# A change to a kernel

A Trainium2 kernel in raw Bass. Each change is traced through the code before it is run; then its result is given, and at the end why.

## The inputs

From the reference program:

~~~python
kernel_name = 'mk_decoder_preln_d2_seqx_r8_73dbb5'
~~~

The reference program's inputs, by name, type and shape:

~~~text
x: float32 [16, 56, 256]
ctx_2048: float32 [16, 1500, 256]
mask_BxSx4224_bf0: bool [16, 56, 528]
L0_attn_W_qkv: float32 [8192, 256]
L0_attn_W_z: float32 [4096, 256]
L0_attn_W_b: float32 [32, 256]
L0_attn_W_a: float32 [32, 256]
L0_attn_conv_w: float32 [8192, 4]
L0_attn_dt_bias: float32 [32]
L0_attn_A_log: float32 [32]
L0_attn_norm_w: float32 [128]
L0_attn_W_out: float32 [256, 4096]
L0_xattn_wq: float32 [256, 256]
L0_xattn_wk: float32 [256, 256]
L0_xattn_wv: float32 [256, 256]
L0_xattn_wo: float32 [256, 256]
L0_ffn_gate_w: float32 [8, 256]
L0_ffn_w1: float32 [8, 512, 256]
L0_ffn_w2: float32 [8, 256, 512]
L0_ffn_w3: float32 [8, 512, 256]
L1_attn_Wq: float32 [256, 256]
L1_attn_bq: float32 [256]
L1_attn_Wk: float32 [128, 256]
L1_attn_bk: float32 [128]
L1_attn_Wv: float32 [128, 256]
L1_attn_bv: float32 [128]
L1_attn_Wo: float32 [256, 256]
L1_attn_bo: float32 [256]
L1_attn_rand_matrix: float32 [8, 16]
L1_xattn_Wq: float32 [256, 2048]
L1_xattn_Wk: float32 [256, 512]
L1_xattn_Wv: float32 [256, 512]
L1_xattn_Wo: float32 [2048, 256]
L1_xattn_q_norm_w: float32 [128]
L1_xattn_k_norm_w: float32 [128]
L1_ffn_W_r: float32 [8, 256]
L1_ffn_b_r: float32 [8]
L1_ffn_W1: float32 [1024, 256]
L1_ffn_b1: float32 [1024]
L1_ffn_W2: float32 [256, 1024]
L1_ffn_b2: float32 [256]
L1_ffn_A1: float32 [8, 8, 256]
L1_ffn_B1: float32 [8, 1024, 8]
L1_ffn_A2: float32 [8, 8, 1024]
L1_ffn_B2: float32 [8, 256, 8]
~~~

## The kernel

This version passes the check below. Parts that the changes do not touch are left out, as marked.

~~~python
from collections import namedtuple
from contextlib import ExitStack
import numpy as np
import concourse.bass as bass
from concourse import mybir
F32 = mybir.dt.float32
F32R = mybir.dt.float32r
ALU = mybir.AluOpType
ACT = mybir.ActivationFunctionType
AX = mybir.AxisListType
BATCH, SEQ, HID = 16, 56, 256
PAIRS = BATCH // 2
PT = 2 * SEQ
TOK = BATCH * SEQ
HALF = TOK // 2
# ... lines 16 to 19 left out
NK, DK, NV, KC = 16, 128, 32, 4
# ... lines 21 to 24 left out
SYS = PAIRS * GV
UNITS = PAIRS * GV // 4
BLK = SEQ // 2
# ... lines 28 to 36 left out
AH, AHKV, AD = 16, 8, 16
AF = AD // 2
QKH = AH + AHKV
# ... lines 40 to 44 left out
def sb(nc, ctx, name, shape, dt=F32):
    return ctx.enter_context(nc.sbuf_tensor(f"{name}_sb", list(shape), dt))
# ... lines 47 to 52 left out
def sems(nc, ctx, tag, names, pairs="", slots=""):
# ... lines 54 to 58 left out
def load_constants(nc, k, t):
    with ExitStack() as ctx:
# ... lines 61 to 68 left out
        def _(pool):
            nc.gpsimd.memset(k.ones[:], 1.0).then_inc(s.filled, 1)
            nc.gpsimd.memset(k.minus_half[:], -0.5).then_inc(s.filled, 1)
            nc.gpsimd.memset(k.half[:], 0.5).then_inc(s.filled, 1)
# ... lines 73 to 76 left out
        s = sems(nc, ctx, "end", "stored")
# ... lines 78 to 82 left out
def layernorm(nc, k, tag, loads, early=(), keep=None):
    with ExitStack() as ctx:
# ... lines 85 to 93 left out
        def _(sp):
            for dst, src in loads:
                sp.dma_start(dst, src).then_inc(s.loaded, 16)
            for dst, src, landed in early:
                sp.dma_start(dst, src).then_inc(landed, 16)
            sp.wait_ge(s.loaded, 16 * len(loads))
        @block.vector
        def _(dve):
# ... lines 102 to 112 left out
            for b in (1, 3):
                dve.wait_ge(s.turned, b + 1)
                nc.vector.tensor_copy(k.xnT[:, b % CC, (b // CC) * HALF:(b // CC + 1) * HALF],
                                      ps[:, b, 0:HALF]).then_inc(s.copied, 1)
# ... lines 117 to 131 left out
        def _(act):
            for b in (0, 2):
                act.wait_ge(s.turned, b + 1)
                nc.scalar.copy(k.xnT[:, b % CC, (b // CC) * HALF:(b // CC + 1) * HALF],
                               ps[:, b, 0:HALF]).then_inc(s.copied, 1)
# ... lines 137 to 139 left out
def gdn_gates(nc, k, t, gdn):
    with ExitStack() as ctx:
# ... lines 142 to 157 left out
        block = ctx.enter_context(nc.Block())
        psv = ps[0:PT, 0, :].rearrange("q (p n) -> q p n", p=PAIRS)
        @block.tensor
        def _(pe):
            for p in range(PAIRS):
                for c in range(CC):
                    last = nc.tensor.matmul(psv[:, p, :], k.xnT[:, c, p * PT:(p + 1) * PT], wba[:, c, :],
                                            start=(c == 0), stop=(c == CC - 1))
            last.then_inc(s.product, 1)
        @block.scalar
        def _(act):
            act.wait_ge(s.product, 1)
            nc.scalar.activation(exp_b[:], psv[:, :, 0:NV], ACT.Exp, scale=-1.0).then_inc(s.expb, 1)
            nc.scalar.activation(rate[:], rows[:, NV:2 * NV], ACT.Exp).then_inc(s.rate, 1)
            act.wait_ge(s.absa, 1)
            nc.scalar.activation(exp_a[:], absa[:], ACT.Exp, scale=-1.0).then_inc(s.expa, 1)
            act.wait_ge(s.expa, 1)
            nc.scalar.activation(ln_a[:], exp_a[:], ACT.Ln, bias=1.0).then_inc(s.lna, 1)
        @block.vector
        def _(dve):
            dve.wait_ge(s.expb, 1)
            nc.vector.tensor_tensor(a[:], psv[:, :, NV:2 * NV],
                                    rows[:, 0:NV].unsqueeze(1).broadcast_to([PT, PAIRS, NV]), ALU.add)\
                .then_inc(s.a_ready, 1)
            dve.wait_ge(s.a_ready, 1)
            nc.vector.scalar_tensor_tensor(out=absa[:], in0=a[:], scalar=-1.0, in1=a[:],
                                           op0=ALU.mult, op1=ALU.max).then_inc(s.absa, 1)
            dve.wait_ge(s.expb, 1)
            nc.vector.tensor_scalar_add(onep[:], exp_b[:], 1.0).then_inc(s.onep, 1)
            dve.wait_ge(s.onep, 1)
            nc.vector.reciprocal(k.beta[:], onep[:]).then_inc(s.done, 1)
            dve.wait_ge(s.lna, 1)
            nc.vector.scalar_tensor_tensor(out=dt[:], in0=a[:], scalar=0.0, in1=ln_a[:],
                                           op0=ALU.max, op1=ALU.add).then_inc(s.dt_ready, 1)
            dve.wait_ge(s.dt_ready, 1)
            dve.wait_ge(s.rate, 1)
            nc.vector.scalar_tensor_tensor(out=k.logdecay[:], in0=dt[:], scalar=-1.0,
                                           in1=rate[:].unsqueeze(1).broadcast_to([PT, PAIRS, NV]),
                                           op0=ALU.mult, op1=ALU.mult).then_inc(s.done, 1)
            dve.wait_ge(s.done, 2)
def gdn_project(nc, k, t, grp, s, ctx):
# ... lines 199 to 205 stand in the diff
    nk = sb(nc, ctx, "gp_nk", [PT, PAIRS])
    proj = pb(nc, ctx, "gp_proj", 4)
    psk = pb(nc, ctx, "gp_psk", 2)
    psv = pb(nc, ctx, "gp_psv", 2)
    block = ctx.enter_context(nc.Block())
    wt = [w[j][:, 0:4 * CC * 128].rearrange("c (i k n) -> c i k n", i=4, k=CC) for j in range(2)]
    wc = [w[j][:, 4 * CC * 128:].rearrange("c (i k) -> c i k", i=4) for j in range(2)]
    STEPS = 4 * (KC - 2)
    def heads():
        for h in range(GK + 1):
            yield (h if h < GK else None), (h - 1 if h else None), grp * GK + h
    @block.sync
    def _(sp):
        for h in range(1, GK):
            if h >= 2:
                sp.wait_ge(s.conv_done, 4 * (grp * GK + h - 1))
            sp.dma_start(w[h % 2][:], t["gdn_w"][grp * GK + h]).then_inc(s.w_in[h % 2], 16)
    @block.tensor
    def _(pe):
# ... lines 225 to 231 stand in the diff
                                        start=(c == 0), stop=(c == CC - 1))
            last.then_inc(s.projected, 1)
        def norms(h, n, which):
            pe.wait_ge(s.squared, 2 * n + which + 1)
            pe.wait_ge(s.v_done, 4 * n)
            for p in range(PAIRS):
                last = nc.tensor.matmul(psv[0:PT, 1, which * PAIRS + p:which * PAIRS + p + 1],
                                        sq[:, which, p * PT:(p + 1) * PT], k.ones[:, 0:1],
                                        start=True, stop=True)
            if which == 1:
                last.then_inc(s.ssq, 1)
        def products(h, n, quads):
            for gp in quads:
                pe.wait_ge(s.gm_done, 4 * n + (gp - 1 if gp >= 2 else 0))
                for e in range(2):
                    p = 2 * gp + e
                    last = nc.tensor.matmul(psk[0:PT, gp % 2, e * 2 * PT:(e + 1) * 2 * PT],
                                            conv[:, h % 2, 0, p * PT:(p + 1) * PT],
                                            conv[:, h % 2, 0:2, p * PT:(p + 1) * PT], start=True, stop=True)
                last.then_inc(s.kq_done, 1)
        def turn_values(h, n, tiles):
            for q in tiles:
                pe.wait_ge(s.conv_done, 4 * n + 3 + q // 2)
                if q == 1:
                    pe.wait_ge(s.nsq_ready, n + 1)
                pe.wait_ge(s.v_done, 4 * n + (q - 1 if q >= 2 else 0))
                for e in range(HPAIRS):
                    p = (q % 2) * HPAIRS + e
                    last = nc.tensor.transpose(psv[0:PT, q % 2, e * 128:(e + 1) * 128],
                                               conv[:, h % 2, 2 + q // 2, p * PT:(p + 1) * PT], k.ident[:])
                last.then_inc(s.v_turned[h % 2], 1)
        for new, old, n in heads():
            for part in range(4):
                for e in range(2):
                    if new is not None:
                        project(new, n, 2 * part + e)
                    if old is not None and part == 0:
                        norms(old, n - 1, e)
                if old is not None:
                    if part < 2:
                        products(old, n - 1, (2 * part, 2 * part + 1))
                    else:
                        turn_values(old, n - 1, (2 * part - 4, 2 * part - 3))
    @block.scalar
    def _(act):
        for h in range(GK):
            n = grp * GK + h
            if h >= 2:
                act.wait_ge(s.kq_done, 4 * (n - 1))
# ... lines 281 to 306 stand in the diff
            dve.wait_ge(s.roots, 2 * n)
            nc.vector.tensor_scalar_max(nsq[:], psv[0:PT, 1, 0:2 * PAIRS].rearrange("q (w p) -> q w p", w=2),
                                        1e-24).then_inc(s.nsq_ready, 1)
            dve.wait_ge(s.nsq_ready, n + 1)
            nc.vector.reciprocal(k.rnk2[:, h, :], nsq[:, 0, :]).then_inc(s.rnk2, 1)
        def mask(h, n, quads):
            for gp in quads:
                dve.wait_ge(s.kq_done, 4 * n + gp + 1)
                nc.vector.tensor_tensor(k.gmtt[:, h * PAIRS * 2 * PT:(h + 1) * PAIRS * 2 * PT]
                                        .rearrange("q (p w) -> q p w", p=PAIRS)[:, 2 * gp:2 * gp + 2, :],
                                        psk[0:PT, gp % 2, 0:4 * PT].rearrange("q (e w) -> q e w", e=2),
                                        k.kqmask[:].unsqueeze(1).broadcast_to([PT, 2, 2 * PT]),
                                        ALU.mult).then_inc(s.gm_done, 1)
        def values(h, n, tiles):
            dve.wait_ge(s.roots, 2 * n + 2)
            for q in tiles:
                dve.wait_ge(s.v_turned[h % 2], 4 * (grp * 2 + h // 2) + q + 1)
                nc.vector.tensor_tensor(k.v[:, h * VPK + q // 2, (q % 2) * HPAIRS:(q % 2 + 1) * HPAIRS, :],
# ... lines 325 to 332 stand in the diff
                    if part == 0:
                        norms(old, n - 1)
                    if part < 2:
                        mask(old, n - 1, (2 * part, 2 * part + 1))
                    else:
                        values(old, n - 1, (2 * part - 4, 2 * part - 3))
                if new is not None:
                    convolve(new, n, part)
    @block.gpsimd
    def _(pool):
        for new, old, n in heads():
            if old is not None:
                pool.wait_ge(s.nsq_ready, n)
                pool.wait_ge(s.v_done, 4 * (n - 1))
                nc.gpsimd.tensor_tensor(nk[:], nsq[:, 0, :], k.half[0:PT, 0:PAIRS], ALU.pow).then_inc(s.roots, 1)
                nc.gpsimd.tensor_tensor(k.rnq[:, old, :], nsq[:, 1, :], k.minus_half[0:PT, 0:PAIRS],
                                        ALU.pow).then_inc(s.roots, 1)
            if new is not None:
                pool.wait_ge(s.ssq, n)
                for which in range(2):
                    pool.wait_ge(s.conv_done, 4 * n + which + 1)
                    nc.gpsimd.tensor_tensor(sq[:, which, :], conv[:, new % 2, which, :], conv[:, new % 2, which, :],
                                            ALU.mult).then_inc(s.squared, 1)
class ContextValues:
    SLOTS = 3
    def __init__(self, nc, k, t, s, ctx, tag, ps, first, tiles_before):
        self.nc, self.k, self.t, self.s, self.ps = nc, k, t, s, ps
        self.first, self.first_piece, self.before = *first, tiles_before
        self.w = sb(nc, ctx, f"{tag}_wv", [128, CC, XKV * XD])
        self.raw = sb(nc, ctx, f"{tag}_vraw", [128, self.SLOTS, CC, 256])
        self.stage = sb(nc, ctx, f"{tag}_vstage", [128, 2, XKV * XD])
    def load_weights(self, sp):
        sp.dma_start(self.w[:], self.t["x_wv"]).then_inc(self.s.v_w, 16)
    def load(self, act, y):
        if y >= self.SLOTS:
            act.wait_ge(self.s.v_ps, self.before + 2 * (y - self.SLOTS + 1))
        act.dma_start(self.raw[:, y % self.SLOTS], self.t["c_pieces"][self.first_piece + y]).then_inc(self.s.v_raw[y % self.SLOTS], 16)
    def product(self, pe, x, uses_before):
        y = x // 2
        slot = y % self.SLOTS
        if x % 2 == 0:
# ... lines 374 to 376 left out
        for c in range(CC):
            last = self.nc.tensor.matmul(self.ps[:, x % 2, :], self.raw[:, slot, c, x % 2 * KT:x % 2 * KT + 128],
                                         self.w[:, c, :], start=(c == 0), stop=(c == CC - 1))
        last.then_inc(self.s.v_ps, 1)
    def evict(self, act, x, tiles):
# ... lines 382 to 384 left out
        self.nc.scalar.copy(self.stage[:, x % 2, :], self.ps[:, x % 2, :]).then_inc(self.s.v_staged, 1)
# ... lines 386 to 393 left out
def gdn_systems_and_solve(nc, k, t, grp, s, ctx):
# ... lines 395 to 398 left out
    prod = sb(nc, ctx, "gv_prod", [2 * SYS, 2, BLK, BLK])
# ... lines 400 to 412 left out
    def return_systems(eng, half):
        eng.wait_ge(s.t_out[half], 16 * (grp + 1))
        eng.wait_ge(s.zeroed, grp + 1)
        for b in range(2):
            r0 = half * SEQ + b * BLK
            eng.dma_start(k.tt[r0:r0 + BLK, :, r0:r0 + BLK],
                          k.scratch_t[half, b].rearrange("m r c -> r m c")).then_inc(s.t_in, 16)
    @block.sync
    def _(sp):
# ... lines 422 to 424 left out
        for part in range(4):
# ... lines 426 to 428 left out
            for half in range(2):
                for b in range(2):
                    r0 = half * SEQ + b * BLK
                    sp.dma_start(k.scratch_a[half, b, m].rearrange("m r c -> r m c"),
                                 k.apt[r0:r0 + BLK, 0, m, r0:r0 + BLK]).then_inc(s.a_out, 16)
        sp.wait_ge(s.a_out, 256 * (grp + 1))
        for half in range(2):
            sp.dma_start(flat(asys[half * SYS:(half + 1) * SYS]),
                         k.scratch_a[half].rearrange("b m r c -> m b (r c)")).then_inc(s.a_in, 16)
        sp.wait_ge(s.z, upto(PAIRS - 1))
        sp.dma_start(wz, t["gdn_wz"][grp][:, :, 512:1024]).then_inc(s.wz_in, 16)
        sp.wait_ge(s.solved, (BLK - 1) * (grp + 1))
        for half in range(2):
            sp.dma_start(k.scratch_t[half].rearrange("b m r c -> m b (r c)"),
                         flat(tsys[half * SYS:(half + 1) * SYS])).then_inc(s.t_out[half], 16)
        return_systems(sp, 0)
    @block.gpsimd
    def _(pool):
# ... lines 447 to 452 left out
        nc.gpsimd.memset(tsys[:], 0.0).then_inc(s.t_zero, 1)
        pool.wait_ge(s.t_zero, 2 * grp + 1)
# ... lines 455 to 457 left out
        nc.gpsimd.tensor_tensor(flat(tsys[:])[:, :, 0:BLK * BLK:BLK + 1], ones, ones, ALU.mult).then_inc(s.t_zero, 1)
        nc.gpsimd.memset(k.gmtt[:], 0.0).then_inc(s.zeroed, 1)
        made.finish(pool, TILES)
        pool.wait_ge(s.t_in, 64 * (grp + 1))
    @block.tensor
    def _(pe):
# ... lines 464 to 472 left out
        for q in range(2):
            pe.wait_ge(s.wz_in, 32 * grp + 16 * (q + 1))
            for p in range(PAIRS):
# ... lines 476 to 478 left out
                for c in range(CC):
                    last = nc.tensor.matmul(ps[0:PT, u % 2, :], k.xnT[:, c, p * PT:(p + 1) * PT], wz[:, c, :],
# ... lines 481 to 485 left out
    def _(act):
        for y in range(made.SLOTS):
            made.load(act, y)
        act.wait_ge(s.lead, 3 * grp + 2)
# ... lines 490 to 505 left out
    def _(dve):
        nc.vector.memset(dec[0][:, :, 0:1], 1.0).then_inc(s.lead, 1)
        nc.vector.memset(dec[1][:, :, 0:1], 1.0).then_inc(s.lead, 1)
        nc.vector.tensor_tensor(cs[:].rearrange("q p (h e) -> q p h e", e=VPK),
                                k.beta[:, :, bass.ds(grp * GV, GV)].rearrange("q p (h e) -> q p h e", e=VPK),
                                k.rnk2[:].rearrange("q h p -> q p h").unsqueeze(3)
                                .broadcast_to([PT, PAIRS, GK, VPK]), ALU.mult).then_inc(s.lead, 1)
        with dve.Fori(0, PAIRS) as p:
            for j in range(2):
                dve.wait_ge(s.lead, 3 * grp + 3)
# ... lines 516 to 526 left out
        dve.wait_ge(s.a_in, 32 * (grp + 1))
        nc.vector.tensor_copy(aturn, asys[:].rearrange("m b j c -> m b c j")).then_inc(s.a_turned, 1)
        dve.wait_ge(s.t_zero, 2 * grp + 2)
        dve.wait_ge(s.a_turned, grp + 1)
        for c in range(1, BLK):
            if c > 1:
                dve.wait_ge(s.solved, (BLK - 1) * grp + c - 1)
            nc.vector.tensor_tensor(prod[:, :, 0:c, 0:c], tsys[:, :, 0:c, 0:c],
                                    aturn[:, :, c, 0:c].unsqueeze(2).broadcast_to([2 * SYS, 2, c, c]),
                                    ALU.mult).then_inc(s.prod, 1)
            dve.wait_ge(s.prod, (BLK - 1) * grp + c)
            nc.vector.tensor_reduce(tsys[:, :, 0:c, c], prod[:, :, 0:c, 0:c], AX.X, ALU.add)\
                .then_inc(s.solved, 1)
def gdn_output(nc, k, t, grp, s, ctx):
# ... lines 541 to 633 left out
    def _(act):
        for i in range(UNITS + 6):
            u = i
            if u < UNITS:
# ... lines 638 to 640 left out
                nc.scalar.copy(y[:, u % 3, :], ps[0:PT, Y[u % 2], :]).then_inc(s.y_ready, 1)
# ... lines 642 to 646 left out
            if u == 0:
                act.wait_ge(s.wo_in, 16 * grp + 16)
                nc.scalar.mul(wo[:], wo[:], k.normw[:]).then_inc(s.wo_scaled, 1)
            u = i - 5
            if 0 <= u < UNITS:
# ... lines 652 to 654 left out
                nc.scalar.copy(ogT[:, u % 2, :], ps[:, T, 0:4 * PT]).then_inc(s.ogT, 1)
# ... lines 656 to 684 left out
            if 0 <= u < UNITS:
                dve.wait_ge(s.osq, upto(u))
                dve.wait_ge(s.mean, upto(u - 1))
                nc.vector.tensor_reduce(ssq[:], quad(osq[:]), AX.X, ALU.add).then_inc(s.ssq_o, 1)
                dve.wait_ge(s.ogn, upto(u - 1))
                nc.vector.tensor_tensor(og[:], ps[0:PT, O, :], k.gate[:, u, :], ALU.mult).then_inc(s.og, 1)
            u = i - 6
            if 0 <= u < UNITS and u % 2:
                p = u // 2
                dve.wait_ge(s.out, upto(u))
                nc.vector.tensor_tensor(k.x[:, p, :], k.x[:, p, :], ps[0:PT, OUT, 0:HID], ALU.add)\
                    .then_inc(s.added, 1)
    @block.gpsimd
    def _(pool):
        pool.wait_ge(s.rq, 2 * grp + 2)
        for i in range(UNITS + 6):
            u = i - 3
            if 0 <= u < UNITS:
                p, q, m = unit(u)
                pool.wait_ge(s.ssq_o, upto(u))
                nc.gpsimd.tensor_tensor(mean[:], ssq[:], rq2[:, p, q * 4:q * 4 + 4], ALU.mult).then_inc(s.mean, 1)
                pool.wait_ge(s.mean, upto(u))
                nc.gpsimd.tensor_tensor(eps[:], mean[:], k.eps6[0:PT, 0:4], ALU.add).then_inc(s.eps, 1)
                pool.wait_ge(s.eps, upto(u))
                nc.gpsimd.tensor_tensor(root[:], eps[:], k.minus_half[0:PT, 0:4], ALU.pow).then_inc(s.root, 1)
                pool.wait_ge(s.root, upto(u))
                nc.gpsimd.tensor_tensor(fac[:], root[:], rq[:, p, q * 4:q * 4 + 4], ALU.mult).then_inc(s.fac, 1)
                pool.wait_ge(s.fac, upto(u))
                pool.wait_ge(s.og, upto(u))
                pool.wait_ge(s.turned, upto(u - 1))
                nc.gpsimd.tensor_tensor(quad(ogn[:]), quad(og[:]), fac[:].unsqueeze(2).broadcast_to([PT, 4, 128]),
                                        ALU.mult).then_inc(s.ogn, 1)
        pool.wait_ge(s.w_in[0], 32 * grp + 48)
def gated_delta_rule(nc, k, t):
    with ExitStack() as ctx:
        k.beta = sb(nc, ctx, "beta", [PT, PAIRS, NV])
        k.logdecay = sb(nc, ctx, "logdecay", [PT, PAIRS, NV])
        k.after = sb(nc, ctx, "after", [PT, PT])
        k.upto = sb(nc, ctx, "upto", [PT, PT])
        k.kqmask = sb(nc, ctx, "kqmask", [PT, 2 * PT])
# ... lines 725 to 731 stand in the diff
        k.v = sb(nc, ctx, "values", [PT, GV, PAIRS, 128])
        k.gmtt = sb(nc, ctx, "gmtt", [PT, GK * PAIRS * 2 * PT])
        k.tt = k.gmtt[:].rearrange("q (m w) -> q m w", w=PT)
        k.apt = sb(nc, ctx, "apt", [PT, 2, SYS, PT])
        k.rnk2 = sb(nc, ctx, "rnk2", [PT, GK, PAIRS])
        k.rnq = sb(nc, ctx, "rnq", [PT, GK, PAIRS])
        k.scratch_a = nc.dram_tensor("scratch_a", [2, 2, SYS, BLK, BLK], F32, kind="Internal").ap()
        k.scratch_t = nc.dram_tensor("scratch_t", [2, 2, SYS, BLK, BLK], F32, kind="Internal").ap()
        with nc.Fori(0, GROUPS) as grp:
            with ExitStack() as inner:
                gdn_project(nc, k, t, grp, s, inner)
            with ExitStack() as both:
                k.gate = sb(nc, both, "gates", [PT, UNITS, 512])
                for part in (gdn_systems_and_solve, gdn_output):
                    with ExitStack() as inner:
                        part(nc, k, t, grp, s, inner)
def context_loads(k, t, p):
    for e in range(2):
        yield k.kvT[:, p % 2, e], t["c_ctxT"][2 * p + e][:, :, 0:CTX], k.ca.t_in[p % 2]
    for e in range(2):
        yield k.kv[:, p % 2, e], t["c_ctx"][2 * p + e], k.ca.n_in[p % 2]
def context_projections(nc, k, t):
    with ExitStack() as ctx:
        wq = sb(nc, ctx, "cp_wq", [128, CC, HID])
        wk = sb(nc, ctx, "cp_wk", [128, CC, HID])
        wv = sb(nc, ctx, "cp_wv", [128, CC, HID])
        layernorm(nc, k, "ln1", [(wq[:], t["c_wq"]), (wk[:], t["c_wk"]), (wv[:], t["c_wv"]), (k.wo[:], t["c_wo"])],
                  early=[load for p in range(2) for load in context_loads(k, t, p)])
        ps = pb(nc, ctx, "cp_ps", 8)
        s = sems(nc, ctx, "cp", "product even odd padded")
        block = ctx.enter_context(nc.Block())
        @block.gpsimd
        def _(pool):
            nc.gpsimd.memset(k.qP[:, :, :, SEQ:], 0.0).then_inc(s.padded, 1)
            pool.wait_ge(s.padded, 1)
        @block.tensor
        def _(pe):
            for n in range(16):
                if n >= 8:
                    pe.wait_ge((s.even, s.odd)[n % 2], (n - 8) // 2 + 1)
                if n < 8:
                    w, f, half = (wq, wk)[n // 4], n // 2 % 2, n % 2
                    for c in range(CC):
                        last = nc.tensor.matmul(ps[:, n, 0:HALF], w[:, c, f * 128:(f + 1) * 128],
                                                k.xnT[:, c, half * HALF:(half + 1) * HALF],
                                                start=(c == 0), stop=(c == CC - 1))
                else:
                    for e in range(2):
                        b = 2 * (n - 8) + e
                        for c in range(CC):
                            last = nc.tensor.matmul(ps[0:SEQ, n % 8, e * HID:(e + 1) * HID],
                                                    k.xnT[:, c, b * SEQ:(b + 1) * SEQ], wv[:, c, :],
                                                    start=(c == 0), stop=(c == CC - 1))
                last.then_inc(s.product, 1)
        def evacuate(eng, n, copy, scaled):
            eng.wait_ge(s.product, n + 1)
            done = (s.even, s.odd)[n % 2]
            if n < 4:
                f, half = n // 2, n % 2
                scaled(k.qP[:, f, half * PAIRS:(half + 1) * PAIRS, 0:SEQ],
                       ps[:, n, 0:HALF].rearrange("d (b n) -> d b n", n=SEQ), 1 / 16).then_inc(done, 1)
            elif n < 8:
                copy(k.knT[:, n // 2 % 2, n % 2 * HALF:(n % 2 + 1) * HALF], ps[:, n, 0:HALF]).then_inc(done, 1)
            else:
                copy(k.vnew[:, 2 * (n - 8):2 * (n - 8) + 2, :].rearrange("q b d -> q (b d)"),
                     ps[0:SEQ, n % 8, :]).then_inc(done, 1)
        @block.scalar
        def _(act):
            for n in range(0, 16, 2):
                evacuate(act, n, nc.scalar.copy, nc.scalar.mul)
# ... lines 802 to 805 left out
def context_softmax(nc, k, t):
    KEYS = CTX + SEQ
# ... lines 808 to 811 left out
    with ExitStack() as ctx:
# ... lines 813 to 829 left out
        def _(sp):
            for p in range(2, PAIRS):
                loads = list(context_loads(k, t, p))
                sp.wait_ge(s.scored, p - 1)
                for dst, src, landed in loads[0:2]:
                    sp.dma_start(dst, src).then_inc(landed, 16)
                sp.wait_ge(s.pv, p - 1)
                for dst, src, landed in loads[2:4]:
                    sp.dma_start(dst, src).then_inc(landed, 16)
        @block.tensor
        def _(pe):
            def scores(p, spans):
                if 0 in spans:
                    pe.wait_ge(k.ca.t_in[p % 2], 32 * (p // 2) + 32)
# ... lines 844 to 850 left out
                if 3 in spans:
                    for c in range(CC):
                        for e in range(2):
                            b = 2 * p + e
                            last = nc.tensor.matmul(ps_s[e * 64:(e + 1) * 64, 3, SPAN - SEQ:SPAN], k.qP[:, c, b, :],
                                                    k.knT[:, c, b * SEQ:(b + 1) * SEQ],
                                                    start=(c == 0), stop=(c == CC - 1))
                    last.then_inc(s.scored, 1)
            def turn_probs(p, rounds):
                for r in rounds:
# ... lines 861 to 863 left out
                    for i in range(r * QT, min(r * QT + QT, NT)):
                        n = KT if i < NKT else SEQ
# ... lines 866 to 868 left out
            def values(p):
# ... lines 870 to 873 left out
                for i in range(NT):
                    for e in range(2):
                        n = KT if i < NKT else SEQ
# ... lines 877 to 908 left out
        def copy_probs(eng, copy, p, r, copied):
            tiles = range(r * QT, min(r * QT + QT, NT))
            n = KT if tiles[0] < NKT else SEQ
            eng.wait_ge(s.turned, 4 * p + r + 1)
            copy(pT[0:n, tiles[0]:tiles[-1] + 1, :].rearrange("q i n -> q (i n)"),
                 ps_t[0:n, r % 2, 0:len(tiles) * 128]).then_inc(copied, 1)
        @block.scalar
        def _(act):
            for i in range(PAIRS + 1):
                new, old, older = present(i)
                if old is not None:
                    for r in (0, 2):
                        copy_probs(act, nc.scalar.copy, old, r, s.act_copied)
# ... lines 922 to 929 left out
        def _(dve):
            for i in range(PAIRS + 2):
# ... lines 932 to 934 left out
                if older is not None:
                    dve.wait_ge(s.o_turned, older + 1)
                    nc.vector.tensor_copy(oT[:].rearrange("d c (e n) -> d c e n", e=2),
                                          ps_x[:, 0, 0:HID].rearrange("d (c e n) -> d c e n", c=CC, e=2)[:, :, :, 0:SEQ])\
# ... lines 939 to 978 left out
def context_attention(nc, k, t):
    with ExitStack() as ctx:
        k.qP = sb(nc, ctx, "ca_qP", [128, CC, BATCH, 64])
        k.knT = sb(nc, ctx, "ca_knT", [128, CC, TOK])
        k.vnew = sb(nc, ctx, "ca_vnew", [SEQ, BATCH, HID])
# ... lines 984 to 986 left out
        k.ca = sems(nc, ctx, "ca", "", pairs="t_in n_in")
        context_projections(nc, k, t)
        context_softmax(nc, k, t)
def route(nc, k, tag, norm_tag, weight, bias, experts=8, loads=(), awaited=None,
          pool_work=None, act_work=None, keep=None):
    N = PAIRS * experts
    with ExitStack() as ctx:
# ... lines 994 to 1002 left out
        more = sb(nc, ctx, f"{tag}_more", [PT, N, experts])
        same = sb(nc, ctx, f"{tag}_same", [PT, N, experts])
        tie = sb(nc, ctx, f"{tag}_tie", [PT, N, experts])
        before = sb(nc, ctx, f"{tag}_before", [PT, N, experts])
# ... lines 1007 to 1017 left out
        def _(sp):
            for dst, src, loaded in loads:
                sp.dma_start(dst, src).then_inc(loaded, 16)
# ... lines 1021 to 1025 left out
        def _(pe):
            for p in range(PAIRS):
                for c in range(CC):
                    last = nc.tensor.matmul(ps[0:PT, 0, p * experts:(p + 1) * experts],
                                            k.xnT[:, c, p * PT:(p + 1) * PT], w[:, c, :],
# ... lines 1031 to 1039 left out
        def _(dve):
# ... lines 1041 to 1047 left out
            raw = ps[0:PT, 0, 0:N].rearrange("q (p e) -> q p e", p=PAIRS)
            if bias is None:
                step(nc.vector.tensor_copy(logit[:], raw))
            else:
                step(nc.vector.tensor_tensor(logit[:], raw, brow[:].unsqueeze(1)
# ... lines 1053 to 1076 left out
def routed_experts(nc, k, t, s, plan):
# ... lines 1078 to 1082 left out
    with ExitStack() as ctx:
# ... lines 1084 to 1087 left out
        before = sb(nc, ctx, "es_before", [128, E0, E0])
        first = sb(nc, ctx, "es_first", [128, E0])
        end = sb(nc, ctx, "es_end", [128, E0])
# ... lines 1091 to 1189 left out
        def _(act):
# ... lines 1191 to 1194 left out
            for n in range(ETILES + 1):
# ... lines 1196 to 1202 left out
                if 0 <= i < ETILES:
# ... lines 1204 to 1206 left out
                    nc.scalar.copy(res[:, i % 3, :], down[:, i % 2, 0:HID]).then_inc(s.evicted, 1)
# ... lines 1208 to 1317 left out
def routed_swiglu(nc, k, t):
    with ExitStack() as ctx:
# ... lines 1320 to 1334 left out
        def second_copy(act):
            nc.scalar.copy(k.xn[:, 1, :, 0:HID], k.xn[:, 0, :, 0:HID]).then_inc(s.copied, 1)
            act.wait_ge(s.plan_in, 16)
            nc.scalar.copy(k.xn[:, :, :, HID], ids).then_inc(s.copied, 1)
# ... lines 1339 to 1343 left out
def feature_products(nc, k, t):
# ... lines 1345 to 1350 left out
    with ExitStack() as ctx:
# ... lines 1352 to 1369 left out
        layernorm(nc, k, "ln3", [(dst[:], t[name]) for dst, name in (
# ... lines 1371 to 1377 left out
        def _(sp):
            for dst, name in ((k.wo, "f_wo"), (k.bo, "f_bo")):
                sp.dma_start(dst[:], t[name]).then_inc(s.loaded, 16)
# ... lines 1381 to 1383 left out
        def _(pe):
            for p in range(PAIRS):
                for c in range(CC):
                    last = nc.tensor.matmul(ps[0:PT, p, :], k.xnT[:, c, p * PT:(p + 1) * PT], w[:, c, :],
# ... lines 1388 to 1414 left out
        def _(act):
# ... lines 1416 to 1421 left out
            for p in range(PAIRS):
# ... lines 1423 to 1425 left out
                nc.scalar.copy(rotT[:, p % 2, :], ps[:, p % 2, 0:3 * PT]).then_inc(s.copied, 1)
# ... lines 1427 to 1430 left out
        def _(dve):
# ... lines 1432 to 1458 left out
            for p in range(PAIRS):
                dve.wait_ge(s.feat, p + 1)
                prod = ps[0:PT, 4 + p % 4, 0:QKH * AF].rearrange("q (h f) -> q h f", f=AF)
                at = arg[:, p * QKH:(p + 1) * QKH, :]
                nc.vector.tensor_copy(at[:, :, 0:AF], prod).then_inc(s.argued, 1)
                nc.vector.tensor_scalar_add(at[:, :, AF:], prod, float(np.pi / 2)).then_inc(s.argued, 1)
# ... lines 1465 to 1472 left out
def feature_mix(nc, k, t):
    QN, KN = AH * AD, AHKV * AD
    with ExitStack() as ctx:
        prod = sb(nc, ctx, "fm_prod", [PT, 2, AH, AHKV, AD])
# ... lines 1477 to 1483 left out
        TILES = BATCH * NKT - FIRST
        made = ContextValues(nc, k, t, k.fv, ctx, "fm", ps_v, (FIRST, FIRST // 2), PRODUCT_TILES)
        s = sems(nc, ctx, "fm", "prod scored prod2 mixed out back turned copied")
        block = ctx.enter_context(nc.Block())
        @block.gpsimd
        def _(pool):
            for p in range(PAIRS):
# ... lines 1491 to 1493 left out
                nc.gpsimd.tensor_tensor(prod[:, p % 2], feat[:, 0:AH, :].unsqueeze(2)
                                        .broadcast_to([PT, AH, AHKV, AD]),
                                        feat[:, AH:, :].unsqueeze(1).broadcast_to([PT, AH, AHKV, AD]),
                                        ALU.mult).then_inc(s.prod, 1)
        @block.vector
        def _(dve):
            for p in range(PAIRS):
                dve.wait_ge(s.prod, p + 1)
                nc.vector.tensor_reduce(score[:, p % 2], prod[:, p % 2], AX.X, ALU.add).then_inc(s.scored, 1)
# ... lines 1503 to 1510 left out
        def _(sp):
            made.load_weights(sp)
            for p in range(PAIRS):
                sp.wait_ge(s.mixed, p + 1)
                for e in range(2):
                    sp.dma_start(k.scratch_f[2 * p + e].rearrange("h t d -> t h d"),
                                 mixed[e * SEQ:(e + 1) * SEQ, p]).then_inc(s.out, 16)
            sp.wait_ge(s.out, 16 * BATCH)
            flat = k.scratch_f.rearrange("b h t d -> (b h t d)").rearrange("(p q n) -> q p n", q=PT, n=HID)
            sp.dma_start(again[:], flat).then_inc(s.back, 16)
        @block.tensor
        def _(pe):
# ... lines 1523 to 1525 left out
            pe.wait_ge(s.back, 16)
# ... lines 1527 to 1533 left out
        def _(act):
# ... lines 1535 to 1539 left out
            for b in range(4):
                act.wait_ge(s.turned, b + 1)
                nc.scalar.mul(k.oT[:, b % CC, (b // CC) * HALF:(b // CC + 1) * HALF], ps[:, b, 0:HALF],
                              2.0 / AD).then_inc(s.copied, 1)
def feature_attention(nc, k, t):
    with ExitStack() as ctx:
# ... lines 1546 to 1550 left out
        k.scratch_f = nc.dram_tensor("scratch_f", [BATCH, AH, SEQ, AD], F32, kind="Internal").ap()
# ... lines 1552 to 1555 left out
def split_piece(nc, k, pool, pre, n, slot):
    pool.wait_ge(pre.raw_in, 16 * n + 16)
    nc.gpsimd.tensor_tensor(k.piece[:, slot, 0], k.raw[:], k.ones[:, 0:1].unsqueeze(2)
                            .broadcast_to([128, CC, KS]), ALU.mult).then_inc(pre.split, 1)
    pool.wait_ge(pre.split, 2 * n + 1)
    nc.gpsimd.tensor_tensor(k.piece[:, slot, 1], k.raw[:], k.piece[:, slot, 0], ALU.subtract)\
        .then_inc(pre.split, 1)
def grouped_queries(nc, k, t, pre):
    QUADS = PAIRS * XKV
    with ExitStack() as ctx:
# ... lines 1566 to 1574 left out
        qT = sb(nc, ctx, "gq_qT", [128, 2, 2, XH, SEQ])
# ... lines 1576 to 1583 left out
        def _(sp):
            sp.dma_start(k.raw[:], t["x_ctxT"][0]).then_inc(pre.raw_in, 16)
            sp.dma_start(wraw[:], t["x_wk"]).then_inc(pre.w_in, 16)
            sp.wait_ge(pre.split, 2)
            sp.dma_start(k.raw[:], t["x_ctxT"][1]).then_inc(pre.raw_in, 16)
# ... lines 1589 to 1594 left out
        def _(pe):
            for u in range(QUADS + 2):
                if u < QUADS:
# ... lines 1598 to 1600 left out
                    for c in range(CC):
                        last = nc.tensor.matmul(ps[0:PT, u % 4, :], k.xnT[:, c, p * PT:(p + 1) * PT],
# ... lines 1603 to 1614 left out
        def _(act):
            act.wait_ge(s.weight, 1)
            for u in range(QUADS + 2):
                if u == QUADS // 4:
                    act.wait_ge(pre.w_in, 16)
                    nc.scalar.copy(k.wk_split[:, 0], wraw[:]).then_inc(pre.w_high, 1)
# ... lines 1621 to 1626 left out
                if v >= 0:
# ... lines 1628 to 1631 left out
                    nc.scalar.mul(qT[:, p % 2, :, g * 4:(g + 1) * 4, :].rearrange("d j h n -> d h j n"),
# ... lines 1633 to 1667 left out
def grouped_softmax(nc, k, t, pre):
# ... lines 1669 to 1675 left out
    with ExitStack() as ctx:
# ... lines 1677 to 1681 left out
        qraw = sb(nc, ctx, "gx_qraw", [128, XH, SEQ])
        qhalf = sb(nc, ctx, "gx_qhalf", [128, 2, 2, XH, SEQ], F32R)
# ... lines 1684 to 1762 left out
        def pairs(eng, task):
            def run(i, tasks, lacking=LACKING):
                before = [TURNS // 2 * i + (NKT // 2 - x) for x in lacking]
                for kind, e, n, bank, uses in tasks:
                    if isinstance(uses, tuple):
                        uses = [before[b] + uses[b] for b in range(2)]
                    elif uses is not None:
                        uses = before[bank] + uses
                    task(i, kind, e, n, bank, uses)
# ... lines 1772 to 1785 left out
        def _(sp):
            def load(n):
                sp.wait_ge(pre.split, 2 * n)
                sp.dma_start(k.raw[:], t["x_ctxT"][n]).then_inc(pre.raw_in, 16)
# ... lines 1790 to 1824 left out
        def _(pe):
# ... lines 1826 to 1836 left out
            def turn_keys(tile, count, bank, use):
                pe.wait_ge(s.k_normed, count + 1)
                pe.wait_ge(copied[bank], use)
                for g in range(XKV):
                    last = nc.tensor.transpose(ps_t[:, bank, g * KT:(g + 1) * KT],
                                               kn[:, tile % 2, g * 128:(g + 1) * 128], k.ident[0:KT, 0:KT])
                last.then_inc(turned[bank], 1)
            def task(i, kind, e, n, bank, use):
# ... lines 1845 to 1858 left out
                elif kind == "turn_keys":
                    slot, count = key_tile(i, e, n)
                    turn_keys(n, count, bank, use)
# ... lines 1862 to 1865 left out
                elif kind == "turn_probs":
                    if n == 0:
                        pe.wait_ge(s.probn, step + 1)
                    pe.wait_ge(copied[bank], use)
                    for x in range(QT):
                        last = nc.tensor.transpose(ps_t[0:KT, bank, x * PT:(x + 1) * PT],
                                                   prob[:, e % 2, (n * QT + x) * KT:(n * QT + x + 1) * KT],
                                                   k.ident[0:PT, 0:PT])
                    last.then_inc(turned[bank], 1)
                elif kind in ("early_values", "late_values"):
# ... lines 1876 to 1881 left out
                    pe.wait_ge(copied[bank], use[bank] - 1 if early else use[bank])
                    pe.wait_ge(copied[1 - bank], use[1 - bank])
# ... lines 1884 to 1901 left out
        def copy_keys(eng, copy, slot, tile, bank, use):
            eng.wait_ge(turned[bank], use + 1)
            copy(kT[:, slot, :, tile * KT:(tile + 1) * KT],
                 ps_t[:, bank, 0:XKV * KT].rearrange("d (g n) -> d g n", g=XKV)).then_inc(copied[bank], 1)
        def copy_probs(eng, copy, e, r, bank, use):
            eng.wait_ge(turned[bank], use + 1)
            copy(pT[:, r * QT:(r + 1) * QT, e % 2, :], ps_t[0:KT, bank, 0:QT * PT].rearrange("q (x n) -> q x n", n=PT))\
                .then_inc(copied[bank], 1)
        @block.scalar
        def _(act):
# ... lines 1912 to 1916 left out
            def task(i, kind, e, n, bank, use):
# ... lines 1918 to 1928 left out
                elif kind == "turn_keys":
                    copy_keys(act, nc.scalar.copy, key_tile(i, e, n)[0], n, bank, use)
                elif kind == "turn_probs" and not dve_copies(n):
                    copy_probs(act, nc.scalar.copy, e, n, bank, use)
                elif kind == "late_values":
# ... lines 1934 to 1936 left out
                    nc.scalar.copy(oT[:, 2 * h:2 * h + 4, j * SEQ:(j + 1) * SEQ],
                                   ps_o[:, 0, 0:2 * PT].rearrange("d (h n) -> d h n", h=4)).then_inc(s.stored, 1)
            def high_keys(slot, count, group, step, copies):
# ... lines 1940 to 1944 left out
                nc.scalar.copy(khalf[:, group % 2, 0], kT[:, slot, group]).then_inc(s.k_high, 1)
            for tile in range(NKT):
                square(tile, tile, tile < 2)
                if tile and (tile - 1) % 2 == 0:
                    copy_keys(act, nc.scalar.copy, 0, tile - 1, 0, (tile - 1) // 2)
# ... lines 1950 to 1952 left out
        def _(pool):
# ... lines 1954 to 1957 left out
            def task(i, kind, e, n, bank, use):
# ... lines 1959 to 1974 left out
            def halve_queries(batch, slot, used):
# ... lines 1976 to 1978 left out
                nc.gpsimd.tensor_tensor(qhalf[:, slot, 0], qraw[:], k.ones[:, 0:1].unsqueeze(2)
                                        .broadcast_to([128, XH, SEQ]), ALU.mult).then_inc(s.q_high, 1)
# ... lines 1981 to 1991 left out
        def _(dve):
# ... lines 1993 to 2003 left out
            def task(i, kind, e, n, bank, use):
# ... lines 2005 to 2020 left out
                elif kind == "turn_probs" and dve_copies(n):
                    copy_probs(dve, nc.vector.tensor_copy, e, n, bank, use)
# ... lines 2023 to 2033 left out
def grouped_attention(nc, k, t):
    k.scratch_q = nc.dram_tensor("scratch_q", [PAIRS, 128, 2, XH, SEQ], F32, kind="Internal").ap()
    with ExitStack() as ctx:
        k.wk_split = sb(nc, ctx, "ga_wk", [128, 2, CC, XKV * XD], F32R)
        k.raw = sb(nc, ctx, "ga_raw", [128, CC, KS])
# ... lines 2039 to 2042 left out
def lora_slots(nc, k, a1):
    ER = E1 * R1
    with ExitStack() as ctx:
# ... lines 2046 to 2049 left out
        s = sems(nc, ctx, "ls", "product onehot chosen weight scaled zeroed masked turned copied low summed")
# ... lines 2051 to 2053 left out
        def _(pool):
            nc.gpsimd.memset(z[:], 0.0).then_inc(s.zeroed, 1)
        @block.tensor
        def _(pe):
            for p in range(PAIRS):
                for c in range(CC):
                    last = nc.tensor.matmul(psv[:, p, :], k.xnT[:, c, p * PT:(p + 1) * PT], a1[:, c, :],
                                            start=(c == 0), stop=(c == CC - 1))
            last.then_inc(s.product, 1)
            for m in range(2):
                for half in range(2):
                    pe.wait_ge(s.masked, 2 * PAIRS + 1 if m else PAIRS)
                    for e in range(HPAIRS):
                        last = nc.tensor.transpose(pt[:, 2 * m + half, e * PT:(e + 1) * PT],
                                                   z[:, m, half * HPAIRS + e, :], k.ident[0:PT, 0:PT])
                    last.then_inc(s.turned, 1)
        @block.scalar
        def _(act):
            for n in range(4):
                act.wait_ge(s.turned, n + 1)
                nc.scalar.copy(k.zs[:, 0, n // 2, (n % 2) * HALF:(n % 2 + 1) * HALF], pt[:, n, 0:HALF])\
                    .then_inc(s.copied, 1)
        @block.vector
        def _(dve):
# ... lines 2078 to 2087 left out
            dve.wait_ge(s.zeroed, 1)
# ... lines 2089 to 2097 left out
            for n in range(4):
                dve.wait_ge(s.copied, n + 1)
                cols = slice((n % 2) * HALF, (n % 2 + 1) * HALF)
                nc.vector.tensor_tensor(k.zs[:, 1, n // 2, cols], pt[:, n, 0:HALF], k.zs[:, 0, n // 2, cols],
                                        ALU.subtract).then_inc(s.low, 1)
def lora_mlp(nc, k, w1s, b1xs, b1, w2a2, b2x, b2):
    FT = F1 // 128
    ER = E1 * R1
    with ExitStack() as ctx:
# ... lines 2107 to 2113 left out
        s = sems(nc, ctx, "lm", "upped differed based changed first_gelued gelued downed weighed parted zeroed summed turned copied last added")
        block = ctx.enter_context(nc.Block())
        N = 2 * FT
        base = sb(nc, ctx, "lm_base", [128, 2, HALF])
        both = sb(nc, ctx, "lm_both", [128, 2, HALF])
        @block.gpsimd
        def _(pool):
            nc.gpsimd.memset(z2[:], 0.0).then_inc(s.zeroed, 1)
        @block.tensor
        def _(pe):
            for n in range(N):
                f, half = n // 2, n % 2
                cols = slice(half * HALF, (half + 1) * HALF)
# ... lines 2127 to 2131 left out
                for x, (weight, values) in enumerate(terms):
                    last = nc.tensor.matmul(up[:, n % 2, 0:HALF], weight, values, start=(x == 0),
# ... lines 2134 to 2137 left out
                for x, (a, b) in enumerate(SPLIT_TERMS):
                    last = nc.tensor.matmul(up[:, 2 + n % 2, 0:HALF], b1xs[:, a, f * 128:(f + 1) * 128],
# ... lines 2140 to 2151 left out
            for half in range(2):
                pe.wait_ge(s.summed, (half + 1) * HPAIRS)
                for e in range(HPAIRS):
                    last = nc.tensor.transpose(pt[:, half, e * PT:(e + 1) * PT], z2[:, half * HPAIRS + e, :],
# ... lines 2156 to 2164 left out
        def _(act):
            for n in range(N + 1):
                if n < N:
                    f, half = n // 2, n % 2
                    act.wait_ge(s.based, n + 1)
                    nc.scalar.activation(hT[:, 0, f, half * HALF:(half + 1) * HALF], base[:, n % 2],
                                         ACT.Gelu_apprx_tanh, bias=b1[:, f:f + 1]).then_inc(s.first_gelued, 1)
                if n:
                    f, half = (n - 1) // 2, (n - 1) % 2
                    act.wait_ge(s.changed, n)
                    nc.scalar.activation(hT[:, 1, f, half * HALF:(half + 1) * HALF], both[:, (n - 1) % 2],
                                         ACT.Gelu_apprx_tanh, bias=b1[:, f:f + 1]).then_inc(s.gelued, 1)
            for half in range(2):
                act.wait_ge(s.turned, half + 1)
                nc.scalar.copy(z2T[:, half * HALF:(half + 1) * HALF], pt[:, half, 0:HALF]).then_inc(s.copied, 1)
        @block.vector
        def _(dve):
# ... lines 2182 to 2184 left out
            for n in range(N):
# ... lines 2186 to 2188 left out
                nc.vector.tensor_copy(base[:, n % 2], up[:, n % 2, 0:HALF]).then_inc(s.based, 1)
# ... lines 2190 to 2193 left out
                nc.vector.tensor_tensor(both[:, n % 2], up[:, 2 + n % 2, 0:HALF], base[:, n % 2], ALU.add)\
                    .then_inc(s.changed, 1)
            dve.wait_ge(s.zeroed, 1)
# ... lines 2197 to 2217 left out
def routed_lora(nc, k, t):
    with ExitStack() as ctx:
# ... lines 2220 to 2241 left out
        to_split = ((k.xs, k.xnT), (w1s, w1), (b1xs, b1x))
        def high_parts(act):
            for parts, src in to_split:
                if src is w1:
                    act.wait_ge(s.loaded, 16 * len(operands))
                nc.scalar.copy(parts[:, 0], src[:]).then_inc(s.high, 1)
        def low_parts(pool):
            for n, (parts, src) in enumerate(to_split):
                pool.wait_ge(s.high, n + 1)
                nc.gpsimd.tensor_tensor(parts[:, 1], src[:], parts[:, 0], ALU.subtract).then_inc(s.low, 1)
            pool.wait_ge(s.low, len(to_split))
        route(nc, k, "r1", "ln5", t["r1_w"], t["r1_b"], loads=[(dst[:], t[name], s.loaded) for dst, name in operands],
# ... lines 2254 to 2257 left out
def decoder(nc, t, out, stages=range(6)):
    with ExitStack() as ctx:
        k = Shared()
        k.x = sb(nc, ctx, "x", [PT, PAIRS, HID])
        k.xnT = sb(nc, ctx, "xnT", [128, CC, TOK])
# ... lines 2263 to 2266 left out
        k.half = sb(nc, ctx, "half", [128, 8])
        k.values_hbm = nc.dram_tensor("values_hbm", [BATCH * NKT, 128, XKV * XD], F32, kind="Internal").ap()
# ... lines 2269 to 2274 left out
def lay_out(**inputs):
# ... lines 2276 to 2298 left out
    same = (r // SEQ) == (c // SEQ)
# ... lines 2300 to 2303 left out
    ctxT = np.zeros((BATCH, 128, CC, CTX + 6), np.float32)
    ctxT[..., 0:CTX] = a["ctx_2048"].reshape(BATCH, CTX, CC, 128).transpose(0, 3, 2, 1)
    o["c_ctxT"] = ctxT
    o["c_pieces"] = f(np.stack([ctxT[:, :, :, y * 2 * KT:y * 2 * KT + 256] for y in range(NKT // 2)], axis=1)
                      .reshape(BATCH * NKT // 2, 128, CC, 256))
    nat = np.zeros((BATCH, 128, NKT, HID), np.float32)
    nat[:, 0:KT] = a["ctx_2048"].reshape(BATCH, NKT, KT, HID).transpose(0, 2, 1, 3)
# ... lines 2311 to 2318 left out
    after = np.zeros((128, 128))
# ... lines 2320 to 2333 left out
    ang = np.arange(SEQ, dtype=np.float32)[:, None] * inv[None, :]
# ... lines 2335 to 2347 left out
    o["x_ctxT"] = f(a["ctx_2048"].reshape(BATCH * NKS, KS, CC, 128).transpose(0, 3, 2, 1))
# ... lines 2349 to 2359 left out
def kernel(**inputs):
# ... lines 2361 to 2369 left out
    return r.results[0]["out"].reshape(BATCH, SEQ, HID)
~~~

## The check

Each version is built for the chip and then run in the instruction-level simulator with its race detector on. The run must end, and the outputs must be finite and agree with the reference within bounds. A version can fail by a data race, a semaphore race, a deadlock, NaN or inf, wrong values, a read of memory that it has not written, or a refusal by the build. The simulator fills memory that was never written with NaN and refuses most reads of bytes that still belong to an earlier tile.

## Change 1, to the kernel above

~~~diff
--- before.py
+++ after.py
@@ -199,7 +199,6 @@
     W = 4 * CC * 128 + 4 * KC
     other = sb(nc, ctx, "gp_w", [128, W])
     w = (k.shared, other)
-    raw = sb(nc, ctx, "gp_raw", [128, 4, BATCH, KC - 1 + SEQ])
     conv = sb(nc, ctx, "gp_conv", [128, 2, 4, TOK])
     sq = sb(nc, ctx, "gp_sq", [128, 2, TOK])
     nsq = sb(nc, ctx, "gp_nsq", [PT, 2, PAIRS])
@@ -225,7 +224,8 @@
         def project(h, n, q):
             if q == 0:
                 pe.wait_ge(s.w_in[h % 2], 16 * (grp * 2 + h // 2) + 16)
-            pe.wait_ge(s.evac, 8 * n + (q - 3 if q >= 4 else 0))
+            if q % 2 == 0:
+                pe.wait_ge(s.conv_done, 4 * n + (q // 2 - 1 if q >= 4 else q // 2 - 2 if h else 0))
             for c in range(CC):
                 last = nc.tensor.matmul(proj[:, q % 4, 0:HALF], wt[h % 2][:, q // 2, c, :],
                                         k.xnT[:, c, (q % 2) * HALF:(q % 2 + 1) * HALF],
@@ -281,26 +281,23 @@
             for q in range(8):
                 tile, half = q // 2, q % 2
                 act.wait_ge(s.projected, 8 * n + q + 1)
-                if h:
-                    act.wait_ge(s.conv_done, 4 * (n - 1) + tile + 1)
                 if q == 4 and h >= 2:
                     act.wait_ge(s.v_turned[h % 2], 4 * (grp * 2 + h // 2))
-                src = proj[:, q % 4, 0:HALF]
-                nc.scalar.copy(raw[:, tile, half * PAIRS:(half + 1) * PAIRS, KC - 1:],
-                               src.rearrange("c (b t) -> c b t", t=SEQ))
-                nc.scalar.mul(conv[:, h % 2, tile, half * HALF:(half + 1) * HALF], src,
+                nc.scalar.mul(conv[:, h % 2, tile, half * HALF:(half + 1) * HALF], proj[:, q % 4, 0:HALF],
                               wc[h % 2][:, tile, KC - 1:KC]).then_inc(s.evac, 1)
     @block.vector
     def _(dve):
         def convolve(h, n, tile):
             dve.wait_ge(s.evac, 8 * n + 2 * tile + 2)
-            dst = conv[:, h % 2, tile, :].rearrange("c (b t) -> c b t", t=SEQ)
+            dst = conv[:, h % 2, tile, :].rearrange("c (e b t) -> c e b t", e=2, t=SEQ)
+            raw = proj[:, tile % 2 * 2:tile % 2 * 2 + 2, 0:HALF].rearrange("c e (b t) -> c e b t", t=SEQ)
             for tap in range(KC - 1):
                 if tap:
                     dve.wait_ge(s.conv_step, STEPS * n + 2 * tile + tap)
                 done = s.conv_done if tap == KC - 2 else s.conv_step
-                nc.vector.scalar_tensor_tensor(out=dst, in0=raw[:, tile, :, tap:tap + SEQ],
-                                               scalar=wc[h % 2][:, tile, tap:tap + 1], in1=dst,
+                back = KC - 1 - tap
+                nc.vector.scalar_tensor_tensor(out=dst[:, :, :, back:], in0=raw[:, :, :, 0:SEQ - back],
+                                               scalar=wc[h % 2][:, tile, tap:tap + 1], in1=dst[:, :, :, back:],
                                                op0=ALU.mult, op1=ALU.add).then_inc(done, 1)
         def norms(h, n):
             dve.wait_ge(s.ssq, n + 1)
@@ -325,8 +322,6 @@
                                         psv[0:PT, q % 2, :].rearrange("q (p d) -> q p d", p=HPAIRS),
                                         nk[:, (q % 2) * HPAIRS:(q % 2 + 1) * HPAIRS].unsqueeze(2)
                                         .broadcast_to([PT, HPAIRS, 128]), ALU.mult).then_inc(s.v_done, 1)
-        nc.vector.memset(raw[:, :, :, 0:KC - 1], 0.0).then_inc(s.padded, 1)
-        dve.wait_ge(s.padded, grp + 1)
         for new, old, n in heads():
             for part in range(4):
                 if old is not None:
@@ -725,7 +720,7 @@
         k.normw = sb(nc, ctx, "normw", [128, 1])
         k.shared = sb(nc, ctx, "shared", [128, 4 * CC * 128 + 4 * KC])
         s = sems(nc, ctx, "gdn", "evac projected squared v_done ssq gm_done kq_done conv_done nsq_ready "
-                 "conv_step padded roots rnk2 lead a_out a_in a_turned solved t_in t_zero zeroed prod "
+                 "conv_step roots rnk2 lead a_out a_in a_turned solved t_in t_zero zeroed prod "
                  "wz_in wo_in v_w v_ps v_staged silu z y_ready d_ready y r r_ready w w_ready o og osq ogn ogT turned out added "
                  "wo_scaled ssq_o mean eps root fac rq", pairs="w_in v_turned emm u_ready dec_ready apt v_out t_out", slots="v_raw")
         gdn_gates(nc, k, t, s)
~~~

### Trace

1. The diff, hunk by hunk.
 - `gdn_project` allocations: the SBUF buffer `raw` ("gp_raw") is dropped.
 - `project` (TensorE): the wait on `s.evac` before every `q` becomes a wait on `s.conv_done` before even `q` only. It guards the banks `proj[:, q % 4]`.
 - The ScalarE loop drops its `conv_done` wait and its copy into `raw`. `mul` from `proj[:, q % 4]` into `conv` remains and increments `evac`.
 - `convolve` (VectorE): `raw` is now a view of two `proj` banks, `tile % 2 * 2` and the next. `dst` gains an `e` dimension, and the padding becomes slices `back:` and `0:SEQ - back`.
 - The memset of the padding and its wait on `padded` go.
 - The semaphore name `padded` leaves the "gdn" list.

2. Sizes. `PT` is 112 and `TOK` 896, so `HALF` is 448. The tiles of [2 * SYS, ...] need at most 128 partitions. `w_in` is counted as `grp * 2 + h // 2` over two parities, which fits `GK` = 4. One `proj` bank holds 448 fp32 values, 1792 bytes of 2048. SBUF use shrinks by 4·16·59·4 = 15104 bytes per partition, so no space question arises.

3. Are the new convolution indices right? The old `raw` had three zero columns in front, so `raw[tap + t]` was x[t + tap − 3]. The new code has `back = KC - 1 - tap`, which is 3, 2, 1 for taps 0, 1, 2. It adds w·x[0:56 − back] to dst[back:]. For tap 0, dst[3] receives x[0], as before. The omitted columns would have received zero. Tile 1 reads banks 2 and 3, written by q = 2 and 3, and e = 0, 1 matches `half`. The arithmetic agrees.

4. Are the operands legal? `in0` is in PSUM, and `in1` and `out` are in SBUF. The PSUM page of the Trainium skill allows at most one PSUM tensor input for a VectorE instruction and says pointer scalars do not count. Here `scalar` is an SBUF [128, 1] slice and only `in0` is PSUM. Free dimensions are e, b, t: three, with strides 512, 56, 1 in `in0` and 448, 56, 1 in `dst`. The skill names three 3-D patterns as one layout of the engine. The [2 * SYS, 2, c, c] multiply of the solve uses three free dimensions too. Nothing printed speaks against the operand.

5. Is the chain inside `convolve` ordered? It first waits `s.evac, 8 * n + 2 * tile + 2`, so both `mul` results of the tile are in `conv`. Tap 1 waits `conv_step` at 8n + 2·tile + 1, and tap 2 waits for +2. Each tile adds two `conv_step` and one `conv_done`. For n = 0, tile 3, the values are 7 and 8, and `STEPS` is 4·2 = 8. The count closes.

6. Does dropping the ScalarE wait on `conv_done` expose `conv`? For h = 1 ScalarE writes slot 1 while VectorE works on slot 0. For h = 2 it returns to slot 0 after `act.wait_ge(s.kq_done, 4 * (n - 1))`, meaning all four products of head 0 have run. TensorE issued those after `norms`, which waited on `squared`. GpSimd's reads of q and k are therefore complete. Tiles 2 and 3 wait for `v_turned[0]` at 4, the turns of head 0, which themselves waited for `conv_done`. `conv` is safe.

7. The new guard on `proj` now carries everything: both ScalarE's read and VectorE's three reads must end before a bank is rewritten. The value is `4 * n + (q // 2 - 1 if q >= 4 else q // 2 - 2 if h else 0)`. Within head 0:
 - q = 0 and 2 wait for 0. Banks 0 to 3 are unused so far.
 - q = 4 waits for 1: tile 0 convolved, so banks 0 and 1 are free.
 - q = 6 waits for 2: tile 1 convolved, so banks 2 and 3 are free.
 Odd q follows its even partner and is covered by the same tile. `conv_done` implies the tile's two `evac` increments, so ScalarE's reads are covered as well.

8. Head 1, n = 1, h = 1. q = 0 writes bank 0. The last user of banks 0 and 1 is tile 2 of head 0 (q = 4, 5). Its third tap raises `conv_done` to 3. The wait is 4·1 + 0 − 2 = 2. That value means only that tiles 0 and 1 are done. q = 2 writes bank 2, last used by tile 3, whose end is `conv_done` = 4, but its wait is 4 + 1 − 2 = 3. Both are one short. The `q >= 4` branch uses q // 2 − 1 for the same distance of two tiles, confirming the count needed.

9. Does another wait cover the gap? Ahead of `project(1, 0)` in TensorE's queue stand the projects of head 0. The last wait among them is `conv_done` 2 at q = 6. There is no `old` in the first trip, hence no norms, products or turns. `w_in[1]` at 16 comes from a DMA issued at the start by SP, without a wait for h = 1. Once q = 6 and 7 are issued, `project(1, 0)` has its counts satisfied. `evac` is no longer waited for, so ScalarE's read of q = 4 in bank 0 is not ordered against it either: `conv_done` = 2 implies only `evac` = 4.

10. Do later trips cover it? For h = 2 the previous trip ends in `turn_values` of head 0, with q = 3. Its waits are `conv_done` at 4, `v_done` at 2 and nothing on head 1. VectorE raises `v_done` to 2 in part 2, before `convolve(1, 2)`. So `project(2, 0)`, waiting for 4·2 − 2 = 6, may again start before tile 2 of head 1 ends at 7. A middle trip, n = 6 with h = 2 in group 1, waits for 22 where 23 is needed. The last, n = 15, h = 3, waits for 58 where 59 is needed. The gap recurs whenever `h` is nonzero.

11. What meets there? TensorE writes bank 0 for head 1 while VectorE may still be reading it in `convolve(0, 2)`, three passes over 2·8·(53 to 55) elements. The PSUM page says that TensorE writing and VectorE or ScalarE reading one bank and quadrant at once is a collision that hardware does not arbitrate. Even apart in time, no wait separates the read from the overwrite.

12. Remaining places. For h = 0 of a later group the wait is 4n, covering all previous heads. SP reloads `w[h % 2]` only after `conv_done` reaches 4·(n − 1), the end of head n − 2, so `wc` stays valid for the taps. `padded` had its only printed gdn uses in the two removed lines. The lowered waits cannot close a cycle: q = 4 needs tile 0, whose inputs are q = 0 and 1, and q = 6 needs tile 1. `conv_done` is raised by VectorE alone, in order behind its own waits.

13. Weighing. Shapes, operands, convolution arithmetic and progress hold. The fault is the cross-head guard, `q // 2 - 2`, first met at `project(1, 0)`. Its matmul into `proj` bank 0 is unordered against both `convolve(0, 2)` and ScalarE's read. The missing order exists on every schedule. Wrong values would be a consequence only where the overwrite really comes before those reads have ended. The forecast is a data race on PSUM, reported in `gdn_project`.

Verdict before the run: it fails with a data race (chance of passing: 4 in 100).

### Result

The version was refused by the build.

~~~text
AssertionError: scalar_tensor_tensor: in0 lowers to [[2048, 128], [512, 2], [56, 8], [1, 53]], which has 3 free dimensions of more than one element; the compiler back end takes at most two besides the partition dimension (contiguous dimensions merge: slice or rearrange the operand so that they do, or issue one scalar_tensor_tensor per outer index) (the compiler back end: "ScalarTensorTensor instruction requires 2D or 3D inputs")
  line 737, in gated_delta_rule: gdn_project(nc, k, t, grp, s, inner)
  line 288, in gdn_project: @block.vector
  line 335, in _: convolve(new, n, part)
  line 299, in convolve: nc.vector.scalar_tensor_tensor(out=dst[:, :, :, back:], in0=raw[:, :, :, 0:SEQ - back],
~~~

## Trying a fix

The message refuses `in0` of the first tap, where `back` is 3. After the partition pair come [512, 2] for the two banks, [56, 8] for the batches of one half, and [1, 53] for `SEQ - back`. None merge: a bank is 512 words but holds 448, and a row of 56 is cut to 53. The new `e` dimension of `raw` set this off; `scalar_tensor_tensor` takes two free dimensions, and once `raw` is split per `e`, `dst[:, :, :, back:]` has to be split with it to cover the same elements. A repair issues one per bank, keeping one increment per tap, since `4 * n` and `STEPS` count so. Behind the refusal lies the short guard of steps 8 to 10: for nonzero `h`, q = 0 needs `conv_done` 4n − 1 and q = 2 needs 4n.

~~~diff
--- before.py
+++ after.py
@@ -226,5 +226,5 @@
                 pe.wait_ge(s.w_in[h % 2], 16 * (grp * 2 + h // 2) + 16)
             if q % 2 == 0:
-                pe.wait_ge(s.conv_done, 4 * n + (q // 2 - 1 if q >= 4 else q // 2 - 2 if h else 0))
+                pe.wait_ge(s.conv_done, 4 * n + (q // 2 - 1 if q >= 4 or h else 0))
             for c in range(CC):
                 last = nc.tensor.matmul(proj[:, q % 4, 0:HALF], wt[h % 2][:, q // 2, c, :],
@@ -297,7 +297,9 @@
                 done = s.conv_done if tap == KC - 2 else s.conv_step
                 back = KC - 1 - tap
-                nc.vector.scalar_tensor_tensor(out=dst[:, :, :, back:], in0=raw[:, :, :, 0:SEQ - back],
-                                               scalar=wc[h % 2][:, tile, tap:tap + 1], in1=dst[:, :, :, back:],
-                                               op0=ALU.mult, op1=ALU.add).then_inc(done, 1)
+                for e in range(2):
+                    last = nc.vector.scalar_tensor_tensor(out=dst[:, e, :, back:], in0=raw[:, e, :, 0:SEQ - back],
+                                                          scalar=wc[h % 2][:, tile, tap:tap + 1],
+                                                          in1=dst[:, e, :, back:], op0=ALU.mult, op1=ALU.add)
+                last.then_inc(done, 1)
         def norms(h, n):
             dve.wait_ge(s.ssq, n + 1)
~~~

Each operand now has two free dimensions, 8 by 53 to 55. The halves are disjoint, and only the second increments, so all counts stay. That rests on VectorE finishing in order, as the earlier ScalarE `copy` without an increment before `mul` did. The guard now gives 4n − 1, 4n, 4n + 1 and 4n + 2 for nonzero `h`. No cycle arises: the awaited tiles need only projections issued earlier. The main risk is the detector rejecting the unmarked first half. Chance of passing: 88 in 100.

The patched version passed the check.

The run confirms that the patched version builds and passes the whole check, though it was not run on a chip. The patch cures the refusal, giving up one instruction per tap for two. The guard hunk was not tested alone. "the awaited tiles need only projections issued earlier" is false: `convolve` also stands behind `mask` and `values`, which wait for `kq_done` and `v_turned`, yet those products and turns are issued earlier too.

## Why change 1 failed

The rule that decides the case comes from the message: a `scalar_tensor_tensor` tensor input may have at most two free dimensions of more than one element, counted after contiguous ones merge.

Before the change the operands kept within it. `raw` was packed in SBUF, and `raw[:, tile, :, tap:tap + SEQ]` has 16 rows of step 59 and 56 elements of step 1. `dst` was written whole. The change moved the read to two PSUM banks whose rows do not run on from one bank to the next, and kept the banks as a dimension of one instruction.

The second fault has its own rule. A bank may be rewritten only after its last reader, and with taps read from `proj` that reader is VectorE, two tiles back. Before the change only ScalarE read `proj`, so the wait on `evac` sufficed. For nonzero `h` the new wait on `conv_done` was one short at q = 0 and q = 2. No run shows its effect, because the build stopped first.

On a chip. The build refuses this version, so no program exists and nothing reaches a chip.

The trace in hindsight. The forecast was wrong about how the version fails. Step 4 wrote the right strides, "512, 56, 1 in `in0`", and then passed the operand. It took support from "three 3-D patterns" and from the solve's multiply. That multiply is a `tensor_tensor`, a different instruction, and a layout's name does not show that `scalar_tensor_tensor` may use it with three free dimensions. The calls of the same instruction in the kernel were the better evidence: `in0=raw[:, tile, :, tap:tap + SEQ]` needs two. Step 2 had the figures, 1792 bytes of 2048, that keep the banks from merging. Step 13's "Shapes, operands" that "hold" repeats the error of step 4. The limit itself is printed only in the message.

Step 12 says "The lowered waits" of q = 4 and q = 6. Those waits were not lowered: `conv_done` at 4n + 1 and 4n + 2 implies `evac` at 8n + 2 and 8n + 4, where the old waits asked for 8n + 1 and 8n + 3. The counts that are too small are those for q = 0 and q = 2 at nonzero `h`. Steps 8 to 10 recount them correctly: 2 against 3 at n = 1, 22 against 23, 58 against 59. The patched version raises those counts. The recount, not a run, shows this second fault.

To carry over. When a change gives a `scalar_tensor_tensor` operand another buffer, slice or view, lower each operand to steps and counts, merge what is contiguous, and check that at most two free dimensions remain. A legal `tensor_tensor` of higher rank settles nothing for it.
